# A change to a kernel

A Trainium2 kernel in raw Bass. Each change is traced through the code before it is run; then its result is given, and at the end why.

## The kernel

This version passes the check below.

~~~python
import concourse.bass as bass
from concourse import mybir
from contextlib import ExitStack
def dcn_ranker_kernel(nc, r_ids, emb, cross_w, cross_b, w1, b1, w2, b2, w3, b3, out_w, out_b, out):
    F32 = mybir.dt.float32
    F32R = mybir.dt.float32r
    I32 = mybir.dt.int32
    U8 = mybir.dt.uint8
    ALU = mybir.AluOpType
    ACT = mybir.ActivationFunctionType
    P = 128
    B, F = r_ids.shape
    H, E = emb.shape
    D = F * E
    N1, N2, N3 = w1.shape[1], w2.shape[1], w3.shape[1]
    CROSS = cross_w.shape[0]
    TILES = B // P
    K1, K2, K3 = D // P, N1 // P, N2 // P
    VECS = CROSS + 1
    W1C = N1 + VECS
    FPK = P // E
    SIZES = [4, 3, 4, 2]
    NG = len(SIZES)
    GROUPS = [list(range(sum(SIZES[:g]), sum(SIZES[:g + 1]))) for g in range(NG)]
    assert sum(SIZES) == K1
    LAST_GROUPS = [[0, 1, 2, 3], [4, 5, 6], [7, 8], [12], [9, 10], [11]]
    assert sorted(sum(LAST_GROUPS, [])) == list(range(K1))
    def groups(t):
        return LAST_GROUPS if t == TILES - 1 else GROUPS
    FIRST = GROUPS[0][-1] * FPK + FPK
    QUICK = 2
    LOW_BITS = 2 ** (H.bit_length() - 1) - 1
    SP_TILES = list(range(2, TILES - 1))
    SP_REGS = 32
    SP_FIELD = GROUPS[2][-1] * FPK + 1
    SP_BUFS = 4
    ACT_TILES = [2, 3, 4, 5, 6, 8, 9, 10, 11, 12, 13, 14, 15]
    ACT_FIELD = GROUPS[2][-1] * FPK
    ACT_BUFS = 2
    ACT_FIRST = 16
    ACT_REGS = 32
    ONE_RUNS = [(SP_FIELD, range(2, TILES - 1)), (ACT_FIELD, range(2, 7)), (ACT_FIELD, range(8, 16))]
    AT_ROWS = [(f, t) for f, tiles in ONE_RUNS for t in tiles]
    assert sorted(AT_ROWS) == sorted([(SP_FIELD, t) for t in SP_TILES] + [(ACT_FIELD, t) for t in ACT_TILES])
    ROW = E * 4
    BEYOND = 2 * H * ROW
    emb_bytes = bass.AP(emb.bitcast(U8).tensor, 0, [[BEYOND, 1], [1, BEYOND]])
    def of_pool(t, f):
        return not (t in SP_TILES and f == SP_FIELD or t in ACT_TILES and f == ACT_FIELD)
    def fields(ks):
        return range(ks[0] * FPK, (ks[-1] + 1) * FPK)
    cut = -(-W1C // 3)
    cut += cut % 2
    PIECES = [(0, cut), (cut, W1C - (W1C - cut) // 2), (W1C - (W1C - cut) // 2, W1C)]
    assert all((b - a) % 2 == 0 and 256 <= b - a <= 512 for a, b in PIECES)
    HB = N1 // P // 2
    assert N1 % P == 0 and N2 == 4 * P and N3 <= 512 and NG % 2 == 0 and HB * P <= 512
    PACED = K1 - 1 + K2 - 1
    NOT_PACED = [5, 9, 12]
    BEHIND = [18, 16, 15, 14, 13, 11, 9, 7, 7, 6, 3, 0, -1]
    SLACK = {1: 2}
    assert len(BEHIND) == K1 and BEHIND[0] < PACED
    WIDTH = N1
    W2K, W3K = WIDTH // N2, WIDTH // N3
    LOADS = [("w1", k, 1) for k in range(K1)]
    LOADS += [("w2", k, W2K) for k in range(0, K2, W2K)]
    LOADS += [("w3", k, W3K) for k in range(0, K3, W3K)]
    HI_AHEAD = [range(0, 6), range(6, 12), range(12, 16), range(16, len(LOADS))]
    COPIES = 5
    COPY_WITH = 7
    LO_WHOLE = [4, 9, 12, 16]
    LO_READ = [5, 10, 13, 17]
    assert all(HI_AHEAD[g].stop > max(COPIES - 1, GROUPS[g][0] - 1 + COPY_WITH - 1) for g in range(NG))
    ctx = ExitStack()
    with ctx:
        def sb(name, shape, dt=F32):
            return ctx.enter_context(nc.sbuf_tensor(name, shape, dt))
        def pb(name):
            return ctx.enter_context(nc.psum_tensor(name, [P, 512], F32))
        def sem(name):
            return ctx.enter_context(nc.semaphore(name))
        with nc.sbuf_tensor("w1_raw", [P, K1, W1C], F32) as w1_raw, nc.sbuf_tensor("w2_raw", [P, K2, N2], F32) as w2_raw, \
                nc.sbuf_tensor("w3_raw", [P, K3, N3], F32) as w3_raw:
            pass
        w1_lo, w2_lo, w3_lo = sb("w1_lo", [P, K1, W1C], F32R), sb("w2_lo", [P, K2, N2], F32R), sb("w3_lo", [P, K3, N3], F32R)
        w1_hi, w2_hi, w3_hi = sb("w1_hi", [P, K1, W1C], F32R), sb("w2_hi", [P, K2, N2], F32R), sb("w3_hi", [P, K3, N3], F32R)
        h1, h2, h3 = sb("h1", [P, N1]), sb("h2", [P, N2]), sb("h3", [P, N3])
        b1_rows, b2_rows, b3_rows = sb("b1_rows", [P, N1]), sb("b2_rows", [P, N2]), sb("b3_rows", [P, N3])
        out_w_rows = sb("out_w_rows", [P, N3])
        out_b_rows = sb("out_b_rows", [P, 1])
        x_buf = [sb(f"x_raw{b}", [P, D]) for b in range(2)]
        xT_hi, xT_lo = sb("xT_hi", [P, K1, P], F32R), sb("xT_lo", [P, K1, P], F32R)
        h1T_hi, h1T_lo = sb("h1T_hi", [P, K2, P], F32R), sb("h1T_lo", [P, K2, P], F32R)
        h2T_hi, h2T_lo = sb("h2T_hi", [P, K3, P], F32R), sb("h2T_lo", [P, K3, P], F32R)
        end_row = sb("end_row", [P, E])
        past = sb("past", [P, TILES * F], I32)
        ids = sb("ids", [P, TILES * F], I32)
        idx = sb("idx", [P, TILES * F], I32)
        assert 2 * TILES * F <= N1
        clamped, wrap = b1_rows[:, 0:TILES * F], b1_rows[:, TILES * F:2 * TILES * F]
        ONE_BY_ONE = len(SP_TILES) + len(ACT_TILES)
        assert (SP_BUFS + ACT_BUFS) * E + ONE_BY_ONE <= TILES * F
        sp_rows = [ids[:, i * E:(i + 1) * E].bitcast(F32) for i in range(SP_BUFS)]
        act_rows = [ids[:, (SP_BUFS + j) * E:(SP_BUFS + j + 1) * E].bitcast(F32) for j in range(ACT_BUFS)]
        sp_cols = ids[:, (SP_BUFS + ACT_BUFS) * E:(SP_BUFS + ACT_BUFS) * E + ONE_BY_ONE].bitcast(F32)
        at_bytes = sb("at_bytes", [ONE_BY_ONE, P], I32)
        VR = (2 * CROSS + 1) * K1
        vec_rows = sb("vec_rows", [VR, P])
        vec_cols = sb("vec_cols", [P, VR])
        identity = sb("identity", [P, P])
        identity_r = sb("identity_r", [P, P], F32R)
        ones = sb("ones", [P, P])
        bias_sums = sb("bias_sums", [P, CROSS, K1])
        products = sb("products", [P, K1])
        sums, partials = sb("sums", [P, CROSS]), sb("partials", [P, CROSS])
        consts = sb("consts", [P, CROSS])
        dots = sb("dots", [P, TILES, VECS])
        h3_dots = sb("h3_dots", [P, TILES])
        scale = sb("scale", [P, TILES])
        term = sb("term", [P, TILES])
        logits = sb("logits", [P, TILES])
        result = sb("result", [P, TILES])
        table = sb("table", [P, 1])
        l1_bank = [pb(f"l1_bank{i}") for i in range(3)]
        l2_bank = pb("l2_bank")
        x_bank = [pb(f"x_bank{i}") for i in range(2)]
        assert all(len(ks) * P <= 512 - E for t in (0, TILES - 1) for ks in groups(t)[1::2])
        end_bank = x_bank[1][:, 512 - E:512]
        h_bank = [pb(f"h_bank{i}") for i in range(2)]
        l3_bank = [x_bank[0]] * (TILES - 1) + [h_bank[1]]
        H1_LAST = [h_bank[0], x_bank[0], h_bank[1], x_bank[1]]
        QB = K2 // len(H1_LAST)
        NH = N2 // 2
        L2_LAST, H2_PARTS = [l2_bank, l1_bank[0]], [range(0, K3 // 2)] + [range(k, k + 1) for k in range(K3 // 2, K3)]
        H2_LAST = [h_bank[0], x_bank[0], x_bank[1]]
        assert len(H2_PARTS) == len(H2_LAST)
        HI_BANK = [l2_bank, h_bank[1], h_bank[0]]
        HALF = WIDTH // 2
        def parts(n):
            name, k, m = LOADS[n]
            of = {"w1": (w1_raw, w1_hi, w1_lo), "w2": (w2_raw, w2_hi, w2_lo), "w3": (w3_raw, w3_hi, w3_lo)}[name]
            return [w[:, k:k + m, 0:WIDTH // m] for w in of]
        def half_of(part, i):
            m = part.shape[1]
            return part[:, :, i * HALF:(i + 1) * HALF] if m == 1 else part[:, i * m // 2:(i + 1) * m // 2, :]
        def like(bank, part):
            return bank[:, 0:HALF].rearrange("p (m c) -> p m c", m=part.shape[1])
        def bank_of(n, i):
            place = 2 * n + i
            return HI_BANK[place % len(HI_BANK)], max(place - len(HI_BANK) + 1, 0)
        def splits_done(n):
            return 2 * (n + 1)
        ids_loaded = sem("ids_loaded")
        end_row_loaded = sem("end_row_loaded")
        vecs_loaded = sem("vecs_loaded")
        rows_loaded = sem("rows_loaded")
        weights_loaded = [sem(f"weights_loaded{n}") for n in range(len(LOADS))]
        hi_staged = sem("hi_staged")
        hi_split = sem("hi_split")
        weights_split = sem("weights_split")
        identity_set = sem("identity_set")
        ones_set = sem("ones_set")
        identity_r_set = sem("identity_r_set")
        vecs_transposed = sem("vecs_transposed")
        vec_cols_ready = sem("vec_cols_ready")
        cross_hi_ready = sem("cross_hi_ready")
        cross_ready = sem("cross_ready")
        partials_ready = sem("partials_ready")
        consts_summed = sem("consts_summed")
        consts_ready = sem("consts_ready")
        gathered = [[sem(f"gathered{b}_{g}") for g in range(NG)] for b in range(2)]
        gathered_last = [sem(f"gathered_last{g}") for g in range(len(LAST_GROUPS))]
        idx_ready = sem("idx_ready")
        x_whole = sem("x_whole")
        x_transposed = sem("x_transposed")
        sp_cols_ready = sem("sp_cols_ready")
        sp_cols_transposed = sem("sp_cols_transposed")
        sp_idx_ready = sem("sp_idx_ready")
        sp_landed = [sem(f"sp_landed{i}") for i in range(SP_BUFS)]
        sp_placed = sem("sp_placed")
        act_landed = [sem(f"act_landed{j}") for j in range(ACT_BUFS)]
        act_placed = sem("act_placed")
        xT_hi_ready = sem("xT_hi_ready")
        xT_ready = sem("xT_ready")
        chunk_done = sem("chunk_done")
        l1_done = sem("l1_done")
        h1_ready = sem("h1_ready")
        dots_ready = sem("dots_ready")
        h1_transposed = sem("h1_transposed")
        h1T_hi_ready = sem("h1T_hi_ready")
        h1T_ready = sem("h1T_ready")
        l2_done = sem("l2_done")
        h2_ready = sem("h2_ready")
        h2_transposed = sem("h2_transposed")
        h2T_hi_ready = sem("h2T_hi_ready")
        h2T_ready = sem("h2T_ready")
        l3_done = sem("l3_done")
        h3_ready = sem("h3_ready")
        h3_read = sem("h3_read")
        chained = sem("chained")
        logits_ready = sem("logits_ready")
        result_ready = sem("result_ready")
        stored = sem("stored")
        block = ctx.enter_context(nc.Block())
        @block.sync
        def _(sync):
            sync.dma_start(ids[:, :], r_ids.rearrange("(p t) f -> p (t f)", p=P)).then_inc(ids_loaded, 16)
            for n, (name, k, m) in enumerate(LOADS):
                src = {"w1": w1, "w2": w2, "w3": w3}[name][k * P:(k + m) * P, :].rearrange("(m p) c -> p m c", m=m)
                sync.dma_start(parts(n)[0], src).then_inc(weights_loaded[n], 16)
            sync.wait_ge(sp_idx_ready, 1)
            for i, t in enumerate(SP_TILES):
                if i >= SP_BUFS:
                    sync.wait_ge(sp_placed, i - SP_BUFS + 1)
                for p in range(0, P, SP_REGS):
                    regs = [sync.alloc_register(f"sp_row{i}_{p + j}") for j in range(SP_REGS)]
                    row = AT_ROWS.index((SP_FIELD, t))
                    sync.load(regs, at_bytes[row:row + 1, p:p + SP_REGS])
                    for j, reg in enumerate(regs):
                        at = sync.snap(reg, donate=True, min_val=0, max_val=(2 * H - 1) * ROW)
                        sync.dma_start(sp_rows[i % SP_BUFS][p + j:p + j + 1, :].bitcast(U8),
                                       emb_bytes[:, bass.DynSlice(at, ROW)], bounds_check="skip_entire_dma").then_inc(sp_landed[i % SP_BUFS], 16)
            sync.wait_ge(result_ready, 2)
            sync.dma_start(out[:, 0].rearrange("(p t) -> p t", p=P), result[:, :]).then_inc(stored, 16)
            sync.wait_ge(stored, 16)
        @block.gpsimd
        def _(pool):
            pool.memset(identity[:, :], 0.0).then_inc(identity_set, 1)
            pool.wait_ge(identity_set, 1)
            pool.affine_select(out=identity[:, :], in_=identity[:, :], compare_op=ALU.not_equal, fill=1.0,
                               base=0, pattern=[[-1, P]], channel_multiplier=1).then_inc(identity_set, 1)
            pool.memset(ones[:, :], 1.0).then_inc(ones_set, 1)
            def other_engines_turn(t, f):
                if f == 2 and t > 2:
                    pool.wait_ge(h2_transposed, t - 1)
                if f == 4:
                    pool.wait_ge(x_transposed, NG * (t - 1) + 3)
                if f == 14:
                    pool.wait_ge(l1_done, len(PIECES) * (t - 1) + 1)
                if f == 16:
                    pool.wait_ge(h1_transposed, 2 * t)
                    pool.wait_ge(l3_done, t - 1)
                    pool.wait_ge(x_transposed, NG * t + 1)
                if f == 22:
                    pool.wait_ge(l2_done, t)
            for t in range(TILES):
                for g, ks in enumerate(groups(t)):
                    if t == 0:
                        pool.wait_ge(idx_ready, 1 if g == 0 else 3)
                    if t >= 2:
                        read = next(i for i, old in enumerate(GROUPS) if ks[-1] in old)
                        pool.wait_ge(x_transposed, NG * (t - 2) + read + 1)
                    landed = gathered_last[g] if t == TILES - 1 else gathered[t % 2][g]
                    for f in fields(ks):
                        if t == 0 and f == QUICK:
                            pool.wait_ge(idx_ready, 2)
                        if t == 0 and f == GROUPS[-1][0] * FPK:
                            pool.wait_ge(x_transposed, 1)
                        if t > 0 and f % FPK == 0 and f // FPK not in NOT_PACED:
                            pool.wait_ge(chunk_done, max(1, PACED * t - BEHIND[f // FPK] - SLACK.get(t, 0)))
                        if t > 1:
                            other_engines_turn(t, f)
                        if not of_pool(t, f):
                            continue
                        dst = x_buf[t % 2][:, f * E:(f + 1) * E]
                        rows = bass.IndirectOffsetOnAxis(ap=idx[:, t * F + f:t * F + f + 1], axis=0)
                        pool.indirect_dma_start(out=dst, out_offset=None, in_=emb, in_offset=rows).then_inc(landed, 16)
        @block.scalar
        def _(act):
            act.dma_start(vec_rows[0:CROSS * K1, :], cross_w.rearrange("v (k p) -> (v k) p", p=P)).then_inc(vecs_loaded, 16)
            act.dma_start(vec_rows[CROSS * K1:VECS * K1, :],
                          out_w[0:D, 0].rearrange("(k p) -> k p", p=P)).then_inc(vecs_loaded, 16)
            act.dma_start(vec_rows[VECS * K1:VR, :], cross_b.rearrange("v (k p) -> (v k) p", p=P)).then_inc(vecs_loaded, 16)
            act.dma_start(end_row[:, :], emb[H - 1:H, :].broadcast_to([P, E])).then_inc(end_row_loaded, 16)
            act.wait_ge(ones_set, 1)
            act.activation(table[:, :], ones[:, 0:1], ACT.Sigmoid)
            act.wait_ge(identity_set, 2)
            act.activation(identity_r[:, :], identity[:, :], ACT.Copy).then_inc(identity_r_set, 1)
            def split_hi(n):
                raw, hi, _ = parts(n)
                act.wait_ge(weights_loaded[n], 16)
                act.activation(hi, raw, ACT.Copy).then_inc(hi_split, 1)
            def load_rows():
                act.wait_ge(idx_ready, 3)
                for rows, vec in ((b1_rows, b1), (b2_rows, b2), (b3_rows, b3), (out_w_rows, out_w[D:D + N3, 0]), (out_b_rows, out_b)):
                    act.dma_start(rows[:, :], vec.rearrange("(o n) -> o n", o=1).broadcast_to([P, rows.shape[1]])).then_inc(rows_loaded, 16)
            fetched = [0]
            def fetch(share):
                while share > 0 and fetched[0] < P * len(ACT_TILES):
                    j, p = fetched[0] // P, fetched[0] % P
                    if p == 0 and j >= ACT_BUFS:
                        act.wait_ge(act_placed, j - ACT_BUFS + 1)
                    row, rows = AT_ROWS.index((ACT_FIELD, ACT_TILES[j])), min(share, P - p)
                    regs = [act.alloc_register(f"act_row{j}_{p + i}") for i in range(rows)]
                    act.load(regs, at_bytes[row:row + 1, p:p + rows])
                    for i, reg in enumerate(regs):
                        at = act.snap(reg, donate=True, min_val=0, max_val=(2 * H - 1) * ROW)
                        act.dma_start(act_rows[j % ACT_BUFS][p + i:p + i + 1, :].bitcast(U8),
                                      emb_bytes[:, bass.DynSlice(at, ROW)], bounds_check="skip_entire_dma").then_inc(act_landed[j % ACT_BUFS], 16)
                    fetched[0] += rows
                    share -= rows
            def x_hi(t, g):
                act.wait_ge(x_transposed, NG * t + g + 1)
                ks = groups(t)[g]
                act.activation(xT_hi[:, ks[0]:ks[-1] + 1, :].rearrange("p k b -> p (k b)"),
                               x_bank[g % 2][:, 0:len(ks) * P], ACT.Copy).then_inc(xT_hi_ready, 1)
            def h2_hi_last(t):
                for i, (ks, bank) in enumerate(zip(H2_PARTS, H2_LAST)):
                    act.wait_ge(h2_transposed, t + i + 1)
                    act.activation(h2T_hi[:, ks[0]:ks[-1] + 1, :].rearrange("p k b -> p (k b)"),
                                   bank[:, 0:len(ks) * P], ACT.Relu).then_inc(h2T_hi_ready, 1)
            def h1_hi_last(t):
                for q, bank in enumerate(H1_LAST):
                    act.wait_ge(h1_transposed, 2 * t + q + 1)
                    act.activation(h1T_hi[:, q * QB:(q + 1) * QB, :].rearrange("p k b -> p (k b)"),
                                   bank[:, 0:QB * P], ACT.Relu).then_inc(h1T_hi_ready, 1)
            def first_step():
                for g in range(NG):
                    for n in HI_AHEAD[g]:
                        split_hi(n)
                        if n == 0:
                            cross_hi()
                    if g == 1:
                        load_rows()
                    if g == NG - 1:
                        act.wait_ge(sp_idx_ready, 1)
                        fetch(ACT_FIRST)
                    x_hi(0, g)
                fetch(ACT_REGS - ACT_FIRST)
                while fetched[0] < P * len(ACT_TILES):
                    fetch(ACT_REGS)
            def last_step(t):
                for g in range(2, len(LAST_GROUPS)):
                    x_hi(t, g)
                h1_hi_last(t)
                h2_hi_last(t)
            def cross_hi():
                act.wait_ge(vecs_transposed, 1)
                act.activation(vec_cols[:, :], h_bank[0][:, 0:VR], ACT.Copy).then_inc(vec_cols_ready, 1)
                act.wait_ge(vec_cols_ready, 1)
                act.activation(w1_hi[:, :, N1:W1C], vec_cols[:, 0:VECS * K1].rearrange("p (v k) -> p k v", v=VECS),
                               ACT.Copy).then_inc(cross_hi_ready, 1)
            first_step()
            last_step(TILES - 1)
            act.wait_ge(logits_ready, 1)
            act.activation(result[:, 0:TILES - 1], logits[:, 0:TILES - 1], ACT.Sigmoid).then_inc(result_ready, 1)
            act.wait_ge(h3_read, TILES)
            act.activation(result[:, TILES - 1:TILES], h3_dots[:, TILES - 1:TILES], ACT.Sigmoid,
                           bias=term[:, TILES - 1:TILES]).then_inc(result_ready, 1)
        @block.vector
        def _(dve):
            links = [0]
            def link(instruction):
                links[0] += 1
                instruction.then_inc(chained, 1)
                dve.wait_ge(chained, links[0])
            def split_lo(n):
                raw, _, lo = parts(n)
                for i in range(2):
                    dve.wait_ge(hi_staged, 2 * n + i + 1)
                    half = half_of(raw, i)
                    dve.tensor_tensor(half_of(lo, i), half, like(bank_of(n, i)[0], half),
                                      ALU.subtract).then_inc(weights_split, 1)
            def place(t, g):
                if t in SP_TILES and SP_FIELD // FPK in groups(t)[g]:
                    i = SP_TILES.index(t)
                    dve.wait_ge(sp_landed[i % SP_BUFS], 16 * P * (i // SP_BUFS + 1))
                    dve.tensor_copy(x_buf[t % 2][:, SP_FIELD * E:(SP_FIELD + 1) * E], sp_rows[i % SP_BUFS]).then_inc(sp_placed, 1)
                if t in ACT_TILES and ACT_FIELD // FPK in groups(t)[g]:
                    j = ACT_TILES.index(t)
                    dve.wait_ge(act_landed[j % ACT_BUFS], 16 * P * (j // ACT_BUFS + 1))
                    dve.tensor_copy(x_buf[t % 2][:, ACT_FIELD * E:(ACT_FIELD + 1) * E], act_rows[j % ACT_BUFS]).then_inc(act_placed, 1)
            def make_whole(t, g):
                place(t, g)
                ks = groups(t)[g]
                a, n = ks[0] * FPK, len(ks) * FPK
                if t == TILES - 1:
                    if any(of_pool(t, f) for f in range(a, a + n)):
                        dve.wait_ge(gathered_last[g], 16 * sum(of_pool(t, f) for f in range(a, a + n)))
                else:
                    dve.wait_ge(gathered[t % 2][g], 16 * sum(of_pool(u, f) for u in range(t % 2, t + 1, 2) for f in range(a, a + n)))
                if t in SP_TILES and SP_FIELD in range(a, a + n):
                    dve.wait_ge(sp_placed, SP_TILES.index(t) + 1)
                if t in ACT_TILES and ACT_FIELD in range(a, a + n):
                    dve.wait_ge(act_placed, ACT_TILES.index(t) + 1)
                dve.copy_predicated(x_buf[t % 2][:, a * E:(a + n) * E].rearrange("p (f e) -> p f e", e=E),
                                    past[:, t * F + a:t * F + a + n].rearrange("p (f o) -> p f o", o=1).broadcast_to([P, n, E]),
                                    end_bank.rearrange("p (o e) -> p o e", o=1).broadcast_to([P, n, E])).then_inc(x_whole, 1)
            def x_hi(t, g):
                dve.wait_ge(x_transposed, NG * t + g + 1)
                ks = groups(t)[g]
                dve.tensor_copy(xT_hi[:, ks[0]:ks[-1] + 1, :].rearrange("p k b -> p (k b)"),
                                x_bank[g % 2][:, 0:len(ks) * P]).then_inc(xT_hi_ready, 1)
            def relu_hi(bank, cols, hi, done):
                dve.tensor_scalar(hi, bank[:, 0:cols], 0.0, None, ALU.max).then_inc(done, 1)
            def h1_hi(t, half):
                dve.wait_ge(h1_transposed, 2 * t + half + 1)
                relu_hi(h_bank[half], HB * P, h1T_hi[:, half * HB:(half + 1) * HB, :].rearrange("p k b -> p (k b)"), h1T_hi_ready)
            def h2_hi(t):
                dve.wait_ge(h2_transposed, t + 1)
                relu_hi(h_bank[0], K3 * P, h2T_hi[:, :, :].rearrange("p k b -> p (k b)"), h2T_hi_ready)
            def x_lo(t, g):
                dve.wait_ge(xT_hi_ready, NG * t + g + 1)
                ks = groups(t)[g]
                dve.tensor_tensor(xT_lo[:, ks[0]:ks[-1] + 1, :].rearrange("p k b -> p (k b)"), x_bank[g % 2][:, 0:len(ks) * P],
                                  xT_hi[:, ks[0]:ks[-1] + 1, :].rearrange("p k b -> p (k b)").bitcast(F32),
                                  ALU.subtract).then_inc(xT_ready, 1)
            def relu_lo(bank, cols, hi, lo, done):
                dve.scalar_tensor_tensor(out=lo, in0=bank[:, 0:cols], scalar=0.0, in1=hi.bitcast(F32),
                                         op0=ALU.max, op1=ALU.subtract).then_inc(done, 1)
            def l1_out(t):
                for i, ((a, b), bank) in enumerate(zip(PIECES, l1_bank)):
                    e = min(b, N1)
                    dve.wait_ge(l1_done, len(PIECES) * t + i + 1)
                    dve.tensor_tensor(h1[:, a:e], bank[:, 0:e - a], b1_rows[:, a:e], ALU.add).then_inc(h1_ready, 1)
            def dots_out(t):
                a = PIECES[-1][0]
                dve.tensor_copy(dots[:, t, :],
                                l1_bank[-1][:, N1 - a:W1C - a]).then_inc(dots_ready, 1)
            def l2_out(t):
                dve.wait_ge(l2_done, t + 1)
                dve.tensor_tensor(h2[:, :], l2_bank[:, 0:N2], b2_rows[:, :], ALU.add).then_inc(h2_ready, 1)
            def l2_out_last(t, i):
                ks = H2_PARTS[i]
                bank, first = (L2_LAST[0], 0) if i == 0 else (L2_LAST[1], NH)
                dve.wait_ge(l2_done, t + (1 if i == 0 else 2))
                a, b = ks[0] * P, (ks[-1] + 1) * P
                dve.tensor_tensor(h2[:, a:b], bank[:, a - first:b - first], b2_rows[:, a:b], ALU.add).then_inc(h2_ready, 1)
            def h2_lo_last(t, i):
                ks, bank = H2_PARTS[i], H2_LAST[i]
                dve.wait_ge(h2T_hi_ready, t + i + 1)
                part = slice(ks[0], ks[-1] + 1)
                relu_lo(bank, len(ks) * P, h2T_hi[:, part, :].rearrange("p k b -> p (k b)"),
                        h2T_lo[:, part, :].rearrange("p k b -> p (k b)"), h2T_ready)
            def l3_out(t):
                dve.wait_ge(l3_done, t + 1)
                dve.tensor_tensor(h3[:, :], l3_bank[t][:, 0:N3], b3_rows[:, :], ALU.add).then_inc(h3_ready, 1)
                dve.wait_ge(h3_ready, t + 1)
                dve.scalar_tensor_tensor(out=h3[:, :], in0=h3[:, :], scalar=0.0, in1=out_w_rows[:, :], op0=ALU.max,
                                         op1=ALU.mult, accum_out=h3_dots[:, t:t + 1]).then_inc(h3_read, 1)
            def h1_lo(t):
                for half in range(2):
                    h1_hi(t, half)
                    dve.wait_ge(h1T_hi_ready, 2 * t + half + 1)
                    part = slice(half * HB, (half + 1) * HB)
                    relu_lo(h_bank[half], HB * P, h1T_hi[:, part, :].rearrange("p k b -> p (k b)"),
                            h1T_lo[:, part, :].rearrange("p k b -> p (k b)"), h1T_ready)
            def h1_lo_last(t):
                for q, bank in enumerate(H1_LAST):
                    dve.wait_ge(h1T_hi_ready, 2 * t + q + 1)
                    part = slice(q * QB, (q + 1) * QB)
                    relu_lo(bank, QB * P, h1T_hi[:, part, :].rearrange("p k b -> p (k b)"),
                            h1T_lo[:, part, :].rearrange("p k b -> p (k b)"), h1T_ready)
            def h2_lo(t):
                dve.wait_ge(h2T_hi_ready, t + 1)
                relu_lo(h_bank[0], K3 * P, h2T_hi[:, :, :].rearrange("p k b -> p (k b)"),
                        h2T_lo[:, :, :].rearrange("p k b -> p (k b)"), h2T_ready)
            def cross_consts():
                b = vec_cols[:, VECS * K1:VR].rearrange("p (v k) -> p v k", v=CROSS)
                link(dve.tensor_copy(bias_sums[:, 0, :], b[:, 0, :]))
                for i in range(1, CROSS):
                    link(dve.tensor_tensor(bias_sums[:, i, :], bias_sums[:, i - 1, :], b[:, i, :], ALU.add))
                for i in range(CROSS):
                    link(dve.tensor_tensor_reduce(out=products[:, :], in0=bias_sums[:, i, :],
                                                  in1=vec_cols[:, (i + 1) * K1:(i + 2) * K1], scale=1.0, scalar=0.0,
                                                  op0=ALU.mult, op1=ALU.add, accum_out=sums[:, i:i + 1]))
                dve.tensor_copy(partials[:, :], sums[:, :]).then_inc(partials_ready, 1)
            def cross_logits():
                dve.wait_ge(consts_ready, 1)
                dve.wait_ge(dots_ready, TILES)
                link(dve.tensor_scalar(scale[:, :], dots[:, :, 0], 1.0, None, ALU.add))
                for i in range(1, CROSS):
                    link(dve.tensor_tensor(term[:, :], scale[:, :], dots[:, :, i], ALU.mult))
                    link(dve.scalar_tensor_tensor(out=scale[:, :], in0=term[:, :], scalar=consts[:, i - 1:i],
                                                  in1=scale[:, :], op0=ALU.add, op1=ALU.add))
                link(dve.tensor_tensor(scale[:, :], scale[:, :], dots[:, :, CROSS], ALU.mult))
                link(dve.tensor_scalar(term[:, :], scale[:, :], consts[:, CROSS - 1:CROSS], out_b_rows[:, 0:1], ALU.add, ALU.add))
                dve.wait_ge(h3_read, TILES - 1)
                dve.tensor_tensor(logits[:, 0:TILES - 1], term[:, 0:TILES - 1], h3_dots[:, 0:TILES - 1],
                                  ALU.add).then_inc(logits_ready, 1)
            def first_step():
                split = 0
                for g in range(NG):
                    for n in range(split, LO_WHOLE[g]):
                        split_lo(n)
                        if n == 0:
                            dve.wait_ge(end_row_loaded, 16)
                            link(dve.tensor_copy(end_bank, end_row[:, :]))
                    make_whole(0, g)
                    for n in range(LO_WHOLE[g], LO_READ[g]):
                        split_lo(n)
                    x_lo(0, g)
                    split = LO_READ[g]
                    if g == 0:
                        cross_consts()
                for n in range(split, len(LOADS)):
                    split_lo(n)
                dve.wait_ge(consts_summed, 1)
                dve.tensor_copy(consts[:, :], h_bank[1][:, 0:CROSS]).then_inc(consts_ready, 1)
                dve.wait_ge(rows_loaded, 5 * 16)
                l1_out(0)
                dots_out(0)
                h1_lo(0)
            def step(t):
                make_whole(t, 0)
                x_hi(t, 0)
                x_lo(t, 0)
                l2_out(t - 1)
                make_whole(t, 1)
                x_hi(t, 1)
                x_lo(t, 1)
                h2_hi(t - 1)
                h2_lo(t - 1)
                for g in range(2, NG):
                    make_whole(t, g)
                    x_hi(t, g)
                    x_lo(t, g)
                l1_out(t)
                dots_out(t)
                h1_lo(t)
                l3_out(t - 1)
            def last_step(t):
                make_whole(t, 0)
                x_hi(t, 0)
                x_lo(t, 0)
                l2_out(t - 1)
                h2_hi(t - 1)
                h2_lo(t - 1)
                make_whole(t, 1)
                x_hi(t, 1)
                x_lo(t, 1)
                l3_out(t - 1)
                for g in range(2, len(LAST_GROUPS)):
                    make_whole(t, g)
                    x_lo(t, g)
                l1_out(t)
                h1_lo_last(t)
                dots_out(t)
                cross_logits()
                l2_out_last(t, 0)
                h2_lo_last(t, 0)
                l2_out_last(t, 1)
                l2_out_last(t, 2)
                h2_lo_last(t, 1)
                h2_lo_last(t, 2)
                l3_out(t)
            def to_indices(a, b):
                c, w = clamped[:, a:b], wrap[:, a:b]
                link(dve.tensor_scalar(c, ids[:, a:b], float(-H), float(H - 1), ALU.max, ALU.min))
                link(dve.tensor_scalar(w, c, 0.0, float(H), ALU.is_lt, ALU.mult))
                link(dve.tensor_tensor(idx[:, a:b], c, w, ALU.add))
                if a >= QUICK:
                    link(dve.tensor_scalar(past[:, a:b], ids[:, a:b], float(H), None, ALU.is_ge))
                    link(dve.tensor_scalar(ids[:, a:b], ids[:, a:b], LOW_BITS, None, ALU.bitwise_and))
                    link(dve.copy_predicated(idx[:, a:b], past[:, a:b], ids[:, a:b]))
                dve.sem_inc(idx_ready, 1)
            dve.wait_ge(ids_loaded, 16)
            to_indices(0, QUICK)
            to_indices(QUICK, FIRST)
            to_indices(FIRST, TILES * F)
            link(dve.tensor_scalar(past[:, 0:QUICK], ids[:, 0:QUICK], float(H), None, ALU.is_ge))
            dve.wait_ge(idx_ready, 3)
            copied = 0
            for field, tiles in ONE_RUNS:
                a, b, every = tiles[0] * F + field, tiles[-1] * F + field, tiles.step
                dve.scalar_tensor_tensor(out=sp_cols[:, copied:copied + len(tiles)], in0=past[:, a:b + 1:every * F], scalar=float(H),
                                         in1=idx[:, a:b + 1:every * F], op0=ALU.mult, op1=ALU.add).then_inc(sp_cols_ready, 1)
                copied += len(tiles)
            dve.wait_ge(cross_hi_ready, 1)
            dve.tensor_tensor(w1_lo[:, :, N1:W1C], vec_cols[:, 0:VECS * K1].rearrange("p (v k) -> p k v", v=VECS),
                              w1_hi[:, :, N1:W1C].bitcast(F32), ALU.subtract).then_inc(cross_ready, 1)
            dve.wait_ge(sp_cols_transposed, 1)
            dve.tensor_scalar(at_bytes[:, :], x_bank[1][0:ONE_BY_ONE, 0:P], float(ROW), None, ALU.mult).then_inc(sp_idx_ready, 1)
            first_step()
            for t in range(1, TILES - 1):
                step(t)
            last_step(TILES - 1)
        @block.tensor
        def _(pe):
            def three_passes(bank_of, hi, lo, w_hi, w_lo, k, last_k):
                for n, (x, w) in enumerate(((hi, w_hi), (hi, w_lo), (lo, w_hi))):
                    for bank, a, b in bank_of:
                        done = pe.matmul(bank[:, 0:b - a], x[:, k, :], w[:, k, a:b],
                                         start=(k == 0 and n == 0), stop=(k == last_k and n == 2))
                return done
            def transpose_x(t, g):
                if NG * t + g >= 2:
                    pe.wait_ge(xT_ready, NG * t + g - 1)
                ks = groups(t)[g]
                pe.wait_ge(x_whole, NG * t + g + 1)
                if g == 0 and t > 1:
                    pe.wait_ge(h3_ready, t - 1)
                for i, k in enumerate(ks):
                    done = pe.transpose(x_bank[g % 2][:, i * P:(i + 1) * P], x_buf[t % 2][:, k * P:(k + 1) * P], identity[:, :])
                done.then_inc(x_transposed, 1)
            def copy_hi(n):
                if n >= len(LOADS):
                    return
                pe.wait_ge(hi_split, n + 1)
                for i in range(2):
                    bank, free_at = bank_of(n, i)
                    if free_at > 0:
                        pe.wait_ge(weights_split, free_at)
                    half = half_of(parts(n)[1], i)
                    pe.matmul(bank[:, 0:HALF], identity_r[:, :], half.rearrange("p m c -> p (m c)"),
                              start=True, stop=True).then_inc(hi_staged, 1)
            def l1(t, g, part=slice(None), first=False):
                ks, last = groups(t)[g][part], groups(t)[-1][-1]
                if not ks:
                    return
                if ks[0] == 0 and t > 0:
                    pe.wait_ge(dots_ready, t)
                pe.wait_ge(xT_ready, NG * t + g + 1)
                for k in ks:
                    if first:
                        pe.wait_ge(weights_split, splits_done(k))
                        pe.wait_ge(hi_split, k + 1)
                    if k != last:
                        three_passes([(l1_bank[i], a, b) for i, (a, b) in enumerate(PIECES)],
                                     xT_hi, xT_lo, w1_hi, w1_lo, k, last).then_inc(chunk_done, 1)
                    else:
                        for i, (a, b) in enumerate(PIECES):
                            three_passes([(l1_bank[i], a, b)], xT_hi, xT_lo, w1_hi, w1_lo, k, last).then_inc(l1_done, 1)
                    if first:
                        copy_hi(k + COPY_WITH)
            def h1_chunks(t, bank, ks):
                for i, k in enumerate(ks):
                    piece = next(n for n, (a, b) in enumerate(PIECES) if (k + 1) * P <= b)
                    pe.wait_ge(h1_ready, len(PIECES) * t + piece + 1)
                    done = pe.transpose(bank[:, i * P:(i + 1) * P], h1[:, k * P:(k + 1) * P], identity[:, :])
                done.then_inc(h1_transposed, 1)
            def transpose_h1(t):
                if t > 0:
                    pe.wait_ge(h2T_ready, t)
                for half in range(2):
                    h1_chunks(t, h_bank[half], range(half * HB, (half + 1) * HB))
            def transpose_h1_last(t):
                pe.wait_ge(h3_ready, t)
                for q, bank in enumerate(H1_LAST):
                    h1_chunks(t, bank, range(q * QB, (q + 1) * QB))
            def l2(t, ks):
                pe.wait_ge(h1T_ready, 2 * t + 1 + ks[-1] // HB)
                if t == 0:
                    last = LOADS.index(("w2", ks[-1] // W2K * W2K, W2K))
                    pe.wait_ge(weights_split, splits_done(last))
                    pe.wait_ge(hi_split, last + 1)
                for k in ks:
                    done = three_passes([(l2_bank, 0, N2)], h1T_hi, h1T_lo, w2_hi, w2_lo, k, K2 - 1)
                    done.then_inc(l2_done if k == K2 - 1 else chunk_done, 1)
            def l2_last(t, half, ks):
                for k in ks:
                    if half == 0 and k % QB == 0:
                        pe.wait_ge(h1T_ready, 2 * t + 1 + k // QB)
                    for n, (x, w) in enumerate(((h1T_hi, w2_hi), (h1T_hi, w2_lo), (h1T_lo, w2_hi))):
                        done = pe.matmul(L2_LAST[half][:, 0:NH], x[:, k, :], w[:, k, half * NH:(half + 1) * NH],
                                         start=(k == 0 and n == 0), stop=(k == K2 - 1 and n == 2))
                    if k == K2 - 1:
                        done.then_inc(l2_done, 1)
            def transpose_h2(t):
                if t == 0:
                    pe.wait_ge(weights_split, splits_done(len(LOADS) - 1))
                pe.wait_ge(h2_ready, t + 1)
                for i in range(K3):
                    done = pe.transpose(h_bank[0][:, i * P:(i + 1) * P], h2[:, i * P:(i + 1) * P], identity[:, :])
                done.then_inc(h2_transposed, 1)
            def transpose_h2_last(t, i):
                pe.wait_ge(h2_ready, t + i + 1)
                for j, k in enumerate(H2_PARTS[i]):
                    done = pe.transpose(H2_LAST[i][:, j * P:(j + 1) * P], h2[:, k * P:(k + 1) * P], identity[:, :])
                done.then_inc(h2_transposed, 1)
            def l3(t, ks=range(0, K3), part=0):
                if t == 0:
                    pe.wait_ge(weights_split, splits_done(len(LOADS) - 1))
                    pe.wait_ge(hi_split, len(LOADS))
                pe.wait_ge(h2T_ready, t + part + 1)
                for k in ks:
                    done = three_passes([(l3_bank[t], 0, N3)], h2T_hi, h2T_lo, w3_hi, w3_lo, k, K3 - 1)
                if k == K3 - 1:
                    done.then_inc(l3_done, 1)
            BODY, LAST = slice(0, -1), slice(-1, None)
            def ahead(t):
                return 1 if t >= TILES - 2 else 2
            def first_step():
                for n in range(COPIES):
                    copy_hi(n)
                transpose_x(0, 0)
                for n in range(COPIES, COPY_WITH):
                    copy_hi(n)
                for g in range(NG):
                    l1(0, g, BODY, first=True)
                    if g < NG - 1:
                        transpose_x(0, g + 1)
                    l1(0, g, LAST, first=True)
                pe.wait_ge(ones_set, 1)
                pe.wait_ge(partials_ready, 1)
                pe.wait_ge(weights_split, splits_done(len(LOADS) - 1))
                pe.matmul(h_bank[1][:, 0:CROSS], ones[:, :], partials[:, :], start=True, stop=True).then_inc(consts_summed, 1)
                pe.wait_ge(consts_ready, 1)
                transpose_h1(0)
            def begin(t):
                l2(t - 1, range(0, HB))
                transpose_x(t, 0)
                l2(t - 1, range(HB, K2))
                l1(t, 0, slice(0, 1))
                transpose_h2(t - 1)
                l1(t, 0, slice(1, -ahead(t)))
                transpose_x(t, 1)
                l1(t, 0, slice(-ahead(t), None))
            def step(t):
                begin(t)
                for g in range(1, NG):
                    l1(t, g, slice(0, -ahead(t)))
                    if g < NG - 1:
                        transpose_x(t, g + 1)
                    l1(t, g, slice(-ahead(t), None))
                transpose_h1(t)
                l3(t - 1)
            def last_step(t):
                begin(t)
                l3(t - 1)
                l1(t, 1, BODY)
                pe.wait_ge(h3_ready, t)
                transpose_x(t, 2)
                l1(t, 1, LAST)
                transpose_x(t, 3)
                l1(t, 2)
                transpose_x(t, 4)
                l1(t, 3)
                l1(t, 4, BODY)
                transpose_x(t, 5)
                l1(t, 4, LAST)
                l1(t, 5)
                transpose_h1_last(t)
                l2_last(t, 0, range(0, K2))
                l2_last(t, 1, range(0, K2 // 2))
                transpose_h2_last(t, 0)
                l2_last(t, 1, range(K2 // 2, K2))
                l3(t, H2_PARTS[0][:1])
                transpose_h2_last(t, 1)
                transpose_h2_last(t, 2)
                l3(t, H2_PARTS[0][1:])
                l3(t, H2_PARTS[1], 1)
                l3(t, H2_PARTS[2], 2)
            pe.wait_ge(identity_set, 2)
            pe.wait_ge(vecs_loaded, 3 * 16)
            pe.transpose(h_bank[0][:, 0:VR], vec_rows[:, :], identity[0:VR, 0:VR]).then_inc(vecs_transposed, 1)
            pe.wait_ge(cross_ready, 1)
            pe.wait_ge(sp_cols_ready, len(ONE_RUNS))
            pe.transpose(x_bank[1][0:ONE_BY_ONE, 0:P], sp_cols, identity[:, :]).then_inc(sp_cols_transposed, 1)
            pe.wait_ge(sp_idx_ready, 1)
            pe.wait_ge(identity_r_set, 1)
            first_step()
            for t in range(1, TILES - 1):
                step(t)
            last_step(TILES - 1)
_INS = ["r_ids", "L0_rec_emb", "L0_rec_cross_w", "L0_rec_cross_b", "L0_rec_w1", "L0_rec_b1", "L0_rec_w2", "L0_rec_b2",
        "L0_rec_w3", "L0_rec_b3", "L0_rec_out_w", "L0_rec_out_b"]
def kernel(**inputs):
    import numpy as _np
    import concourse.bacc as _bacc
    from concourse import mybir as _mybir
    from concourse.bass_utils import run_bass_kernel_spmd as _run
    nc = _bacc.Bacc("TRN2", target_bir_lowering=False, num_devices=1)
    arrays, args = {}, []
    for name in _INS:
        a = _np.ascontiguousarray(inputs[name])
        if a.ndim == 0:
            a = a.reshape(1)
        arrays[f"in_{name}"] = a
        args.append(nc.dram_tensor(f"in_{name}", a.shape, _mybir.dt.from_np(a.dtype), kind="ExternalInput").ap())
    rows = inputs["r_ids"].shape[0]
    args.append(nc.dram_tensor("out_0", (rows, 1), _mybir.dt.float32, kind="ExternalOutput").ap())
    dcn_ranker_kernel(nc, *args)
    r = _run(nc, [arrays], core_ids=[0])
    return r.results[0]["out_0"]
~~~

## The check

Each version is built for the chip and then run in the instruction-level simulator with its race detector on. The run must end, and the outputs must be finite and agree with the reference within bounds. A version can fail by a data race, a semaphore race, a deadlock, NaN or inf, wrong values, a read of memory that it has not written, or a refusal by the build. The simulator fills memory that was never written with NaN and refuses most reads of bytes that still belong to an earlier tile. The race detector takes semaphore waits and drains, with what follows from them, as order. Queue order serves between TensorE's matmuls and transposes, except in the row-tile case below; on another engine it does not order a compute instruction's write after an earlier compute instruction's read, whatever the distance. It also counts as data races, when nothing orders them, two engines on one PSUM bank and 32-partition quadrant, reads included; two matmuls from different row tiles of one tiling mode into one bank and quadrant; and two Pool instructions in which different Q7 cores both read or both write the same 16 partitions, the cores being counted from each operand's start partition. A wait on an engine's compute instruction covers its earlier compute instructions. Most reads of SBUF or PSUM bytes last written under another tensor's name are refused, padding included.

## Change 1, to the kernel above

~~~diff
--- before.py
+++ after.py
@@ -127,9 +127,11 @@
         assert all(len(ks) * P <= 512 - E for t in (0, TILES - 1) for ks in groups(t)[1::2])
         end_bank = x_bank[1][:, 512 - E:512]
         h_bank = [pb(f"h_bank{i}") for i in range(2)]
-        l3_bank = [x_bank[0]] * (TILES - 1) + [h_bank[1]]
-        H1_LAST = [h_bank[0], x_bank[0], h_bank[1], x_bank[1]]
-        QB = K2 // len(H1_LAST)
+        l3_bank = h_bank[1]
+        H1_BANK = [h_bank[0], x_bank[0], h_bank[1], x_bank[1]]
+        QUARTERS = len(H1_BANK)
+        QB = K2 // QUARTERS
+        assert HB % QB == 0
         NH = N2 // 2
         L2_LAST, H2_PARTS = [l2_bank, l1_bank[0]], [range(0, K3 // 2)] + [range(k, k + 1) for k in range(K3 // 2, K3)]
         H2_LAST = [h_bank[0], x_bank[0], x_bank[1]]
@@ -238,7 +240,7 @@
                 if f == 14:
                     pool.wait_ge(l1_done, len(PIECES) * (t - 1) + 1)
                 if f == 16:
-                    pool.wait_ge(h1_transposed, 2 * t)
+                    pool.wait_ge(h1_transposed, QUARTERS * t)
                     pool.wait_ge(l3_done, t - 1)
                     pool.wait_ge(x_transposed, NG * t + 1)
                 if f == 22:
@@ -310,8 +312,8 @@
                     act.activation(h2T_hi[:, ks[0]:ks[-1] + 1, :].rearrange("p k b -> p (k b)"),
                                    bank[:, 0:len(ks) * P], ACT.Relu).then_inc(h2T_hi_ready, 1)
             def h1_hi_last(t):
-                for q, bank in enumerate(H1_LAST):
-                    act.wait_ge(h1_transposed, 2 * t + q + 1)
+                for q, bank in enumerate(H1_BANK):
+                    act.wait_ge(h1_transposed, QUARTERS * t + q + 1)
                     act.activation(h1T_hi[:, q * QB:(q + 1) * QB, :].rearrange("p k b -> p (k b)"),
                                    bank[:, 0:QB * P], ACT.Relu).then_inc(h1T_hi_ready, 1)
             def first_step():
@@ -393,9 +395,9 @@
                                 x_bank[g % 2][:, 0:len(ks) * P]).then_inc(xT_hi_ready, 1)
             def relu_hi(bank, cols, hi, done):
                 dve.tensor_scalar(hi, bank[:, 0:cols], 0.0, None, ALU.max).then_inc(done, 1)
-            def h1_hi(t, half):
-                dve.wait_ge(h1_transposed, 2 * t + half + 1)
-                relu_hi(h_bank[half], HB * P, h1T_hi[:, half * HB:(half + 1) * HB, :].rearrange("p k b -> p (k b)"), h1T_hi_ready)
+            def h1_hi(t, q):
+                dve.wait_ge(h1_transposed, QUARTERS * t + q + 1)
+                relu_hi(H1_BANK[q], QB * P, h1T_hi[:, q * QB:(q + 1) * QB, :].rearrange("p k b -> p (k b)"), h1T_hi_ready)
             def h2_hi(t):
                 dve.wait_ge(h2_transposed, t + 1)
                 relu_hi(h_bank[0], K3 * P, h2T_hi[:, :, :].rearrange("p k b -> p (k b)"), h2T_hi_ready)
@@ -434,20 +436,20 @@
                         h2T_lo[:, part, :].rearrange("p k b -> p (k b)"), h2T_ready)
             def l3_out(t):
                 dve.wait_ge(l3_done, t + 1)
-                dve.tensor_tensor(h3[:, :], l3_bank[t][:, 0:N3], b3_rows[:, :], ALU.add).then_inc(h3_ready, 1)
+                dve.tensor_tensor(h3[:, :], l3_bank[:, 0:N3], b3_rows[:, :], ALU.add).then_inc(h3_ready, 1)
                 dve.wait_ge(h3_ready, t + 1)
                 dve.scalar_tensor_tensor(out=h3[:, :], in0=h3[:, :], scalar=0.0, in1=out_w_rows[:, :], op0=ALU.max,
                                          op1=ALU.mult, accum_out=h3_dots[:, t:t + 1]).then_inc(h3_read, 1)
             def h1_lo(t):
-                for half in range(2):
-                    h1_hi(t, half)
-                    dve.wait_ge(h1T_hi_ready, 2 * t + half + 1)
-                    part = slice(half * HB, (half + 1) * HB)
-                    relu_lo(h_bank[half], HB * P, h1T_hi[:, part, :].rearrange("p k b -> p (k b)"),
+                for q in range(QUARTERS):
+                    h1_hi(t, q)
+                    dve.wait_ge(h1T_hi_ready, QUARTERS * t + q + 1)
+                    part = slice(q * QB, (q + 1) * QB)
+                    relu_lo(H1_BANK[q], QB * P, h1T_hi[:, part, :].rearrange("p k b -> p (k b)"),
                             h1T_lo[:, part, :].rearrange("p k b -> p (k b)"), h1T_ready)
             def h1_lo_last(t):
-                for q, bank in enumerate(H1_LAST):
-                    dve.wait_ge(h1T_hi_ready, 2 * t + q + 1)
+                for q, bank in enumerate(H1_BANK):
+                    dve.wait_ge(h1T_hi_ready, QUARTERS * t + q + 1)
                     part = slice(q * QB, (q + 1) * QB)
                     relu_lo(bank, QB * P, h1T_hi[:, part, :].rearrange("p k b -> p (k b)"),
                             h1T_lo[:, part, :].rearrange("p k b -> p (k b)"), h1T_ready)
@@ -499,8 +501,8 @@
                 dve.tensor_copy(consts[:, :], h_bank[1][:, 0:CROSS]).then_inc(consts_ready, 1)
                 dve.wait_ge(rows_loaded, 5 * 16)
                 l1_out(0)
+                h1_lo(0)
                 dots_out(0)
-                h1_lo(0)
             def step(t):
                 make_whole(t, 0)
                 x_hi(t, 0)
@@ -515,10 +517,11 @@
                     make_whole(t, g)
                     x_hi(t, g)
                     x_lo(t, g)
+                    if g == 2:
+                        l3_out(t - 1)
                 l1_out(t)
+                h1_lo(t)
                 dots_out(t)
-                h1_lo(t)
-                l3_out(t - 1)
             def last_step(t):
                 make_whole(t, 0)
                 x_hi(t, 0)
@@ -588,8 +591,6 @@
                     pe.wait_ge(xT_ready, NG * t + g - 1)
                 ks = groups(t)[g]
                 pe.wait_ge(x_whole, NG * t + g + 1)
-                if g == 0 and t > 1:
-                    pe.wait_ge(h3_ready, t - 1)
                 for i, k in enumerate(ks):
                     done = pe.transpose(x_bank[g % 2][:, i * P:(i + 1) * P], x_buf[t % 2][:, k * P:(k + 1) * P], identity[:, :])
                 done.then_inc(x_transposed, 1)
@@ -632,25 +633,27 @@
             def transpose_h1(t):
                 if t > 0:
                     pe.wait_ge(h2T_ready, t)
-                for half in range(2):
-                    h1_chunks(t, h_bank[half], range(half * HB, (half + 1) * HB))
+                    pe.wait_ge(h3_ready, t)
+                for q, bank in enumerate(H1_BANK):
+                    h1_chunks(t, bank, range(q * QB, (q + 1) * QB))
             def transpose_h1_last(t):
                 pe.wait_ge(h3_ready, t)
-                for q, bank in enumerate(H1_LAST):
+                for q, bank in enumerate(H1_BANK):
                     h1_chunks(t, bank, range(q * QB, (q + 1) * QB))
             def l2(t, ks):
-                pe.wait_ge(h1T_ready, 2 * t + 1 + ks[-1] // HB)
                 if t == 0:
                     last = LOADS.index(("w2", ks[-1] // W2K * W2K, W2K))
                     pe.wait_ge(weights_split, splits_done(last))
                     pe.wait_ge(hi_split, last + 1)
                 for k in ks:
+                    if k % QB == 0:
+                        pe.wait_ge(h1T_ready, QUARTERS * t + k // QB + 1)
                     done = three_passes([(l2_bank, 0, N2)], h1T_hi, h1T_lo, w2_hi, w2_lo, k, K2 - 1)
                     done.then_inc(l2_done if k == K2 - 1 else chunk_done, 1)
             def l2_last(t, half, ks):
                 for k in ks:
                     if half == 0 and k % QB == 0:
-                        pe.wait_ge(h1T_ready, 2 * t + 1 + k // QB)
+                        pe.wait_ge(h1T_ready, QUARTERS * t + 1 + k // QB)
                     for n, (x, w) in enumerate(((h1T_hi, w2_hi), (h1T_hi, w2_lo), (h1T_lo, w2_hi))):
                         done = pe.matmul(L2_LAST[half][:, 0:NH], x[:, k, :], w[:, k, half * NH:(half + 1) * NH],
                                          start=(k == 0 and n == 0), stop=(k == K2 - 1 and n == 2))
@@ -674,7 +677,7 @@
                     pe.wait_ge(hi_split, len(LOADS))
                 pe.wait_ge(h2T_ready, t + part + 1)
                 for k in ks:
-                    done = three_passes([(l3_bank[t], 0, N3)], h2T_hi, h2T_lo, w3_hi, w3_lo, k, K3 - 1)
+                    done = three_passes([(l3_bank, 0, N3)], h2T_hi, h2T_lo, w3_hi, w3_lo, k, K3 - 1)
                 if k == K3 - 1:
                     done.then_inc(l3_done, 1)
             BODY, LAST = slice(0, -1), slice(-1, None)
@@ -710,16 +713,16 @@
                 begin(t)
                 for g in range(1, NG):
                     l1(t, g, slice(0, -ahead(t)))
+                    if g == 1:
+                        l3(t - 1)
                     if g < NG - 1:
                         transpose_x(t, g + 1)
                     l1(t, g, slice(-ahead(t), None))
                 transpose_h1(t)
-                l3(t - 1)
             def last_step(t):
                 begin(t)
                 l3(t - 1)
                 l1(t, 1, BODY)
-                pe.wait_ge(h3_ready, t)
                 transpose_x(t, 2)
                 l1(t, 1, LAST)
                 transpose_x(t, 3)
~~~

### Trace

1. The hunks in order:
 - `l3_bank` becomes `h_bank[1]` for every tile. `H1_LAST` is renamed `H1_BANK`, with `QUARTERS` = 4, and `QB` is unchanged in value.
 - Pool's pacing wait at `f == 16` becomes `QUARTERS * t`.
 - ACT's `h1_hi_last` counts 4 per tile.
 - DVE's `h1_hi` and `h1_lo` go by quarter over h_bank[0], x_bank[0], h_bank[1], x_bank[1]. `l3_out` reads `h_bank[1]`, and `h1_lo_last` counts 4 per tile.
 - `dots_out` moves behind `h1_lo`. `l3_out(t - 1)` moves to the end of g == 2.
 - PE: `transpose_x` loses its `h3_ready` wait, and `transpose_h1` uses four banks and gains `h3_ready >= t`. `l2` and `l2_last` wait per quarter. `l3(t - 1)` moves into g == 1. `last_step` loses an `h3_ready` wait.

2. Shapes. `SIZES` gives K1 = 13, and `ACT_TILES` ending at 15 with `AT_ROWS` gives TILES = 16. N2 = 512 and K3 = 4. With K2 = 8, HB is 4 and QB is 2, so `HB % QB == 0` holds. One quarter fills columns 0:256 of its bank, and eight banks are still allocated. With E = 64, `end_bank` is columns 448:512 of x_bank[1], so the quarter does not overlap its bytes. A transpose or `start` clears bits, not data, per the Trainium skill's PSUM page, so the stored end row survives.

3. Counts of `h1_transposed`. Each tile now increments it four times, through one `done.then_inc` per `h1_chunks`. DVE waits for 4t+q+1 at t = 0 (1 to 4), t = 7 (29 to 32) and t = 14 (57 to 60). ACT waits for 61 to 64 at t = 15. Pool at tile t waits for 4t, meaning tile t-1 is complete. No old `2 * t` remains on this semaphore.

4. Counts of `h1T_hi_ready` and `h1T_ready`. DVE adds 4 of each per tile through t = 14, reaching 60. At t = 15 ACT adds the hi ones after `h1_transposed >= 61`, which follows all DVE hi increments. `l2(t, 0..3)` waits for 4t+1 at k = 0 and 4t+2 at k = 2; the second half waits for 4t+3 and 4t+4. `l2_last` waits for 61 to 64. Each wait covers the two chunks read after it, and the counts agree.

5. Does quarter 3 in x_bank[1] collide with `copy_predicated` reading `end_bank`? The last such read of tile t is `make_whole(t, 3)`, ahead of `l1_out(t)` on DVE. PE's quarter 3 waits for `h1_ready`, incremented by `l1_out(t)`, so those reads are covered. The next read, `make_whole(t+1, 0)`, comes after `h1_lo(t)` has waited for `h1_transposed >= 4t+4`. Both sides are closed.

6. Do the quarters overwrite x data still being read? `x_lo(t, 2)` (x_bank[0]) and `x_lo(t, 3)` (x_bank[1]) precede `l1_out(t)`. In tile 0 ACT reads too, but `x_lo` waits for `xT_hi_ready`, so the DVE increment carries ACT's reads. In the other direction, `transpose_x(t+1, 0)` writes x_bank[0] after `x_whole >= 4(t+1)+1`, which DVE raises after `h1_lo(t)`. `transpose_x(t+1, 1)` waits for a still later `x_whole`.

7. Quarters 0 and 2. h_bank[0] was last read by `h2_lo(t-1)`, and `h2T_ready >= t` covers it. h_bank[1] was last read by `l3_out(t-1)`, and the new `pe.wait_ge(h3_ready, t)` covers it. At t = 0 the consts copy is covered by `consts_ready`, and the HI_BANK readers by `weights_split`.

8. `l3(t-1)` now writes h_bank[1] in step(t). The earlier readers are `h1_hi` and `h1_lo` of quarter 2 in tile t-1. Before this PE has run all of `l2(t-1)`, whose k = 6 wait is `h1T_ready >= 4(t-1)+4`, so they are finished. For the final `l3(15)`, `l2_last` has waited for 64 first; DVE's lo operations had themselves waited for ACT's hi operations.

9. The removed waits. The `h3_ready` waits in `transpose_x` and in `last_step` kept x_bank[0] from being overwritten before `l3_out` read it. That read is now in h_bank[1]. In the last step `transpose_h1_last` still waits for `h3_ready >= 15` before touching h_bank[1]. The other duty, ordering ACT's first increments of `xT_hi_ready` in the last step behind DVE's, rests on `transpose_x(15, 2)` waiting for `x_whole >= 63`, issued after `x_lo(15, 1)`.

10. Is there a cycle from the moved `l3` pair? Take t = 7. PE does `begin(7)`, including `transpose_h2(6)` and `transpose_x(7, 1)`, then chunk 4, then `l3(6)` waiting for `h2T_ready >= 7`. DVE reaches `h2_lo(6)` after `x_lo(7, 1)`, whose transposes are already issued. DVE then runs group 2; PE finishes `l3(6)` before `transpose_x(7, 2)`, so `l3_out(6)` finds `l3_done >= 7`. Then `make_whole(7, 3)` frees `transpose_x(7, 3)`. At t = 14, `ahead` is 1 and the order is the same. At t = 1, `l3(0)` also waits for weights that were split in the first step. No cycle.

11. `dots_out` behind `h1_lo`. The transposes need the three `h1_ready` increments and not `dots_ready`, so `h1_lo` does not wait for dots. `l1(t+1, 0)` still waits for `dots_ready >= t+1`, protecting all three l1 banks. Between them PE writes only the l2 and x banks.

12. Pool pacing. At f = 16, tile t needs h1 transposes of tile t-1, `l3(t-2)` (now earlier, in step t-1) and `transpose_x(t, 0)`, which needs only group 0, already issued. At f = 22, `l2(t-1)` likewise needs only group 0 of tile t. `chunk_done` still grows by 12 + 7 = 19 a tile, in the same sequence.

13. Is h3 rewritten before DVE's own earlier read of it has finished? DVE queue order would not serve. After `l3_out(t-1)` comes `make_whole(t, 3)`; its `x_whole` is awaited by PE, and `x_hi(t, 3)` awaits `x_transposed`. That chain covers the read before the next `l3_out`. h1T_hi and h1T_lo are rewritten only after `transpose_h1(t)`, behind `l2(t-1)` on PE, so those reads are covered as well.

14. Legality. DVE takes one PSUM input per operation, and the outputs are the same SBUF tensors. `l3` is one unbroken group in h_bank[1] in steps 1 to 14. At t = 15 its parts are separated only by transposes into x_bank[0] and x_bank[1].

15. Weighing: no fault was found. The riskiest new access is PE writing quarter 3 into x_bank[1], which holds the end row that DVE reads. `h1_ready` closes it before, and DVE's wait for `QUARTERS * t + q + 1` closes it after. The forecast is that the version passes.

Verdict before the run: it passes the check (chance of passing: 93 in 100).

### Result

The version passed the check. It also gave the right result on a Trainium2 chip.

## Why change 1 passed

A near version failed with a data race:

~~~text
PsumBankConflict: PSUM bank conflict (core 0): DVE READ(h_bank0) and the earlier PE WRITE(h_bank0) both use PSUM bank 6, partitions 0-31, and nothing orders them: the earlier instruction is PE instruction #173 and engine DVE is only synchronized with PE instructions through #171.
Prior Instruction I-6526 :  PE Matmult wait:S[h1_ready]>=2 out=[dt.float32@h_bank0_set+384:[[512, 128], [1, 128]]] in=[dt.float32@identity_set:[[128, 128], [1, 128]], dt.float32@h1_set+384:[[1024, 128], [1, 128]]] start_tensor_calc=True stop_tensor_calc=True is_transpose=True tile_size=(128, 128) tile_position=(0, 0)  update:S[h1_transposed]++1
[cut]
~~~

From that version to this one (the hunks that bear on the fault; 8 others are left out):

~~~diff
--- before.py
+++ after.py
@@ -397,9 +396,7 @@
             def relu_hi(bank, cols, hi, done):
                 dve.tensor_scalar(hi, bank[:, 0:cols], 0.0, None, ALU.max).then_inc(done, 1)
-            def h1_quarter(q):
-                return h_bank[q * QB // HB][:, q * QB % HB * P:(q * QB % HB + QB) * P]
             def h1_hi(t, q):
                 dve.wait_ge(h1_transposed, QUARTERS * t + q + 1)
-                relu_hi(h1_quarter(q), QB * P, h1T_hi[:, q * QB:(q + 1) * QB, :].rearrange("p k b -> p (k b)"), h1T_hi_ready)
+                relu_hi(H1_BANK[q], QB * P, h1T_hi[:, q * QB:(q + 1) * QB, :].rearrange("p k b -> p (k b)"), h1T_hi_ready)
             def h2_hi(t):
                 dve.wait_ge(h2_transposed, t + 1)
@@ -449,8 +446,8 @@
                     dve.wait_ge(h1T_hi_ready, QUARTERS * t + q + 1)
                     part = slice(q * QB, (q + 1) * QB)
-                    relu_lo(h1_quarter(q), QB * P, h1T_hi[:, part, :].rearrange("p k b -> p (k b)"),
+                    relu_lo(H1_BANK[q], QB * P, h1T_hi[:, part, :].rearrange("p k b -> p (k b)"),
                             h1T_lo[:, part, :].rearrange("p k b -> p (k b)"), h1T_ready)
             def h1_lo_last(t):
-                for q, bank in enumerate(H1_LAST):
+                for q, bank in enumerate(H1_BANK):
                     dve.wait_ge(h1T_hi_ready, QUARTERS * t + q + 1)
                     part = slice(q * QB, (q + 1) * QB)
@@ -633,5 +626,5 @@
                         copy_hi(k + COPY_WITH)
             def h1_chunks(t, bank, ks):
-                for i, k in enumerate(ks, ks[0] % HB if t < TILES - 1 else 0):
+                for i, k in enumerate(ks):
                     piece = next(n for n, (a, b) in enumerate(PIECES) if (k + 1) * P <= b)
                     pe.wait_ge(h1_ready, len(PIECES) * t + piece + 1)
@@ -641,11 +634,10 @@
                 if t > 0:
                     pe.wait_ge(h2T_ready, t)
-                if t in EARLY:
                     pe.wait_ge(h3_ready, t)
-                for q in range(QUARTERS):
-                    h1_chunks(t, h_bank[q * QB // HB], range(q * QB, (q + 1) * QB))
+                for q, bank in enumerate(H1_BANK):
+                    h1_chunks(t, bank, range(q * QB, (q + 1) * QB))
             def transpose_h1_last(t):
                 pe.wait_ge(h3_ready, t)
-                for q, bank in enumerate(H1_LAST):
+                for q, bank in enumerate(H1_BANK):
                     h1_chunks(t, bank, range(q * QB, (q + 1) * QB))
             def l2(t, ks):
~~~

The easiest place to break is the new overlap inside `transpose_h1`: DVE starts on quarter q after `QUARTERS * t + q + 1`, while PE may already be transposing quarter q + 1. PE waits there for `h1_ready`, but nothing makes it wait for DVE's reads of quarter q. `H1_BANK = [h_bank[0], x_bank[0], h_bank[1], x_bank[1]]` keeps this legal, since no two of the four quarters share a bank.

The near version put two quarters in one bank: `h_bank[q * QB // HB]`, with `h1_quarter` reading the matching half. The named write goes to `h_bank0_set+384` from `h1_set+384`. That is chunk 3, the last of quarter 1. Its wait `h1_ready>=2` fits t = 0 and the second piece. DVE was synchronized through #171, likely the end of quarter 0, and the write is #173. The DVE read is likely `h1_hi` or the `relu_lo` of quarter 0; the message does not name it. The columns differ, but the message and the skill's PSUM page both go by bank and quadrant. The passing kernel before the change was protected by transposing a whole half before its single increment.

The reused x banks hold too: PE waits for `h1_ready` before writing them, DVE raises the next tile's `x_whole` after `h1_lo`, and `pe.wait_ge(h3_ready, t)` guards `h_bank[1]`.

The trace in hindsight. The forecast was right. Steps 5 to 9 decided it: the reuse of each bank between tiles is closed by waits that recount correctly (such as `x_whole >= 63`). The 61 to 64 at t = 15 in steps 3 and 4 and the 19 `chunk_done` a tile in step 12 recount too. None states the main risk, PE filling the next quarter while DVE reads the last one; step 2 only gives each quarter its own bank.

Step 11 is false in "Between them PE writes only the l2 and x banks": between `l1(t)` and `l1(t+1)`, `transpose_h1(t)` also writes `h_bank[0]` and `h_bank[1]`. The l1 banks are still untouched, so its conclusion holds. Step 2's 16 tiles are inferred, as B is not printed. The result settles the doubts about deadlock in step 10 and about the end row in steps 2 and 5.

To carry over. When a transpose handoff between PE and DVE is cut into finer pieces, check that the piece being written and the piece being read lie in different PSUM banks, since disjoint columns of one bank and quadrant still conflict; then check each reused bank's last reader against a wait.
